# A change to a kernel

A Trainium2 kernel in raw Bass. Each change is traced through the code before it is run; then its result is given, and at the end why.

## The inputs

From the reference program:

~~~python
kernel_name = 'mk_dlrm_tower_d1_rec_r8_5b49fd'
~~~

The reference program's inputs, by name, type and shape:

~~~text
dense_ctx: float32 [512, 16]
ids: int32 [512, 32]
tbl_0: float32 [12500, 64]
tbl_1: float32 [125000, 64]
tbl_2: float32 [1000, 64]
tbl_3: float32 [12500, 64]
tbl_4: float32 [125000, 64]
tbl_5: float32 [1250, 64]
tbl_6: float32 [12500, 64]
tbl_7: float32 [1250, 64]
tbl_8: float32 [12500, 64]
tbl_9: float32 [125000, 64]
tbl_10: float32 [1250, 64]
tbl_11: float32 [1000, 64]
tbl_12: float32 [1000, 64]
tbl_13: float32 [1000, 64]
tbl_14: float32 [12500, 64]
tbl_15: float32 [1000, 64]
tbl_16: float32 [1250, 64]
tbl_17: float32 [1250, 64]
tbl_18: float32 [12500, 64]
tbl_19: float32 [1250, 64]
tbl_20: float32 [12500, 64]
tbl_21: float32 [1000, 64]
tbl_22: float32 [1250, 64]
tbl_23: float32 [1250, 64]
tbl_24: float32 [12500, 64]
tbl_25: float32 [1000, 64]
tbl_26: float32 [1000, 64]
tbl_27: float32 [1000, 64]
tbl_28: float32 [1250, 64]
tbl_29: float32 [1000, 64]
tbl_30: float32 [1000, 64]
tbl_31: float32 [1000, 64]
W_top1: float32 [272, 512]
b_top1: float32 [512]
W_top2: float32 [512, 256]
b_top2: float32 [256]
W_top3: float32 [256, 1]
L0_rec_W0: float32 [128, 1024]
L0_rec_b0: float32 [128]
L0_rec_W1: float32 [128, 2048]
L0_rec_b1: float32 [128]
L0_rec_W2: float32 [128, 2048]
L0_rec_b2: float32 [128]
~~~

## The kernel

This version passes the check below. Lines that stand in the diff are not repeated here, as marked.

~~~python
from contextlib import ExitStack
import concourse.bass as bass
from concourse import mybir
FP32 = mybir.dt.float32
INT32 = mybir.dt.int32
ALU = mybir.AluOpType
ACT = mybir.ActivationFunctionType
B, NF, K = 512, 32, 64
C = 64
P = 128
DENSE = 16
BANK = 512
GROUPS = B // P
TILES = 8
SMP = 2 * TILES
STEPS = B // SMP
IN_GROUP = P // SMP
QUARTERS = 4
FQ = NF // QUARTERS
PAIRS_OF_STEPS = STEPS // 2
LOOKUP_PAIRS = PAIRS_OF_STEPS - QUARTERS
# ... lines 22 to 28 stand in the diff
LOW_B = TOP_B + TOP
X_A2 = LOW_B + LOW
# ... lines 31 to 45 stand in the diff
    with ctx:
        def sb(name, shape, dt=FP32):
            return ctx.enter_context(nc.sbuf_tensor(name, shape, dt))
        def ps(name, shape):
            return ctx.enter_context(nc.psum_tensor(name, shape, FP32))
        def sem(name):
            return ctx.enter_context(nc.semaphore(name))
        XCOLS, PCOLS = GROUPS * NF * C, TILES * COLS
        xp = sb("xp", [P, XCOLS + 2 * PCOLS])
        X_rows = xp[:, 0:XCOLS].rearrange("p (u s) -> p u s", s=C)
        PX = [xp[:, XCOLS + e * PCOLS:XCOLS + (e + 1) * PCOLS].rearrange("p (t c) -> p t c", t=TILES)
              for e in range(2)]
        T_flat = sb("T_sb", [P, SMP * PF * NF])
        T_sb = T_flat[:, :].rearrange("p (h t z y) -> p h t z y", h=2, t=TILES, z=PF)
        PT = sb("PT", [P, SLOTS, BANK])
        E_q = sb("E_q", [P, FQ, K])
        H_sb = sb("H_sb", [P, BANK])
        H_T = sb("H_T", [P, TILES, C])
# ... lines 64 to 71 stand in the diff
        kept = sb("kept", [P, 2, KEEP])
        ident = sb("ident", [P, P])
        ids_0 = sb("ids_0", [P, NF], INT32)
        ids_g = sb("ids_g", [P, NF], INT32)
        Wt1 = sb("Wt1", [P, 2, 512])
        Wt1d = sb("Wt1d", [DENSE, 512])
        Wt2 = sb("Wt2", [P, 4, 256])
# ... lines 79 to 98 stand in the diff
        h2 = T_flat[:, 3072:4096].rearrange("p (m b) -> p m b", m=2)
        y_sb = T_flat[0:1, 4096:4608]
        kept_out = nc.dram_tensor("kept_out", [STEPS, P, KEEP], FP32, kind="Internal").ap()
        psT = ps("psT", [P, 4, BANK])
        psP = ps("psP", [P, 2, BANK])
# ... lines 104 to 111 stand in the diff
        zb_ready = sem("zb_ready")
        w_tr = sem("w_tr")
        w_evac = sem("w_evac")
        first_rows = [sem(f"first_rows{q}") for q in range(QUARTERS)]
        rows_in = sem("rows_in")
# ... lines 117 to 122 stand in the diff
        lot_evac = [sem(f"lot_evac{k}") for k in range(2)]
        p_used = sem("p_used")
        h_evac = sem("h_evac")
        h_tr = sem("h_tr")
        ht_ready = sem("ht_ready")
        t_ready = sem("t_ready")
        a_evac = sem("a_evac")
        b_evac = sem("b_evac")
        mirrored = sem("mirrored")
        g1_kept = sem("g1_kept")
        g0_evac = sem("g0_evac")
        kept_sent = sem("kept_sent")
        kept_free = sem("kept_free")
        turns = sem("turns")
        g2_ready = sem("g2_ready")
# ... lines 138 to 149 stand in the diff
            sp.dma_start(ids_0[:, :], ids[0:P, :]).then_inc(ids0_in, 16)
            sp.dma_start(W1_raw.rearrange("p i z -> p (i z)"), W1).then_inc(w1_in, 16)
# ... lines 152 to 166 stand in the diff
            sp.dma_start(Wt3[:, :], W_top3.rearrange("(a p) o -> p (a o)", p=P),
                         allow_slow_non_contiguous=True).then_inc(small_in, 16)
            sp.dma_start(bt1[:, :], b_top1.rearrange("(m p) -> p m", p=P),
                         allow_slow_non_contiguous=True).then_inc(small_in, 16)
            sp.dma_start(bt2[:, :], b_top2.rearrange("(m p) -> p m", p=P),
                         allow_slow_non_contiguous=True).then_inc(small_in, 16)
            sp.sem_inc(kept_free, 2)
            def send(n, e):
                sp.wait_ge(g1_kept, n + 1)
                sp.dma_start(kept_out[bass.ds(n, 1), :, :].rearrange("a p c -> (a p) c"), kept[:, e, :])\
# ... lines 177 to 187 stand in the diff
        @block.gpsimd
        def _(pool):
            nc.gpsimd.memset(ident[:, :], 0.0).then_inc(identity, 1)
            pool.wait_ge(identity, 1)
            nc.gpsimd.affine_select(out=ident[:, :], in_=ident[:, :], compare_op=ALU.not_equal, fill=1.0,
                                    base=0, pattern=[[-1, P]], channel_multiplier=1).then_inc(identity, 1)
            pool.wait_ge(ids0_in, 16)
            for z in range(NF):
                nc.gpsimd.indirect_dma_start(
                    out=E_0[:, z, :], out_offset=None, in_=tables[z],
                    in_offset=bass.IndirectOffsetOnAxis(ap=ids_0[:, z:z + 1], axis=0),
                ).then_inc(first_rows[z // FQ], 16)
            def lookups(g, q):
                pool.wait_ge(x_tr, QUARTERS * g + q)
                pool.sem_inc(lookups_begun, 1)
                if q == 0:
                    pool.dma_start(ids_g[:, :], ids[bass.ds(g * P, P), :]).then_inc(idsg_in, 16)
                    pool.wait_ge(idsg_in, 16 * g)
                    pool.sem_inc(lookups_begun, 1)
                for z in range(FQ * q, FQ * q + FQ):
                    nc.gpsimd.indirect_dma_start(
                        out=E_q[:, z - FQ * q, :], out_offset=None, in_=tables[z],
                        in_offset=bass.IndirectOffsetOnAxis(ap=ids_g[:, z:z + 1], axis=0),
                    ).then_inc(rows_in, 16)
            with pool.Fori(1, GROUPS) as g:
                for q in range(QUARTERS):
                    lookups(g, q)
        @block.tensor
        def _(pe):
            mm = nc.tensor.matmul
            def transposed_to(out, rows, first, eye):
                n = rows.shape[1]
                return mm(out[first:first + n], rows, eye, start=True, stop=True, tile_position=(0, first))
            def x_transposes(rows, bank):
                for a in range(FQ):
                    for h in range(2):
                        last = transposed_to(psP[:, bank, C * a:C * a + C], rows[:, a, :], C * h,
                                             ident[:, C * h:C * h + C])
                last.then_inc(x_tr, 1)
            def lot_transposes(m, e, c, lot):
                if c:
                    pe.wait_ge(lot_evac[lot], NCH * m + c)
                c0 = WIDE_A + P * c
                for a in range(LOT):
                    last = nc.tensor.transpose(psP[:, lot, P * a:P * a + P],
                                               PX[e][:, lot * LOT + a, c0:c0 + P], ident[:, :])
                last.then_inc(p_tr, 1)
            def h_matmuls(m, e, c):
                k = 2 * c
                for lot in range(2):
                    pe.wait_ge(lot_evac[lot], NCH * m + c + 1)
                for lot in range(2):
                    last = mm(psH[C * lot:C * lot + C, :], W0T[:, c, :],
                              PT[:, (LOTS * e + k + lot) % SLOTS, :],
                              start=(c == 0), stop=(c == NCH - 1), tile_position=(0, C * lot))
                last.then_inc(p_used, 1)
            def h_transposes(m):
                pe.wait_ge(h_evac, m + 1)
                for a in range(LOT):
                    last = nc.tensor.transpose(psT[:, 0, P * a:P * a + P], H_sb[:, P * a:P * a + P],
                                               ident[:, :])
                last.then_inc(h_tr, 1)
            count = [0]
            def next_bank():
                k = count[0]
                count[0] += 1
                if k >= 4:
                    pe.wait_ge(w_evac, k - 3)
# ... lines 256 to 261 stand in the diff
                    for part in range(2):
                        transposed_to(bank[:, P * a:P * a + C], W1_raw[:, 0:C, PF * part + z + a],
                                      C * part, ident[:, 0:C])
# ... lines 265 to 270 stand in the diff
                for a in range(8):
# ... lines 272 to 277 stand in the diff
                for a in range(4):
                    for part in range(2):
                        last = transposed_to(bank[:, P * a:P * a + P], W2_raw[:, 0:C, PF * part + y + a],
                                             C * part, ident[:, :])
                last.then_inc(w_tr, 1)
            bank = next_bank()
            for g in range(GROUPS):
                last = nc.tensor.transpose(bank[0:DENSE, P * g:P * g + P], d_raw[:, g, :], ident[:, :])
            last.then_inc(w_tr, 1)
            pe.wait_ge(w0_sym, 1)
            bank = next_bank()
# ... lines 289 to 308 stand in the diff
                m, f = n + 1, 1 - e
                if lookups:
                    pe.wait_ge(rows_in, 8 * FQ * (n + 2))
                    pe.wait_ge(lot_evac[1], NCH * (n + 1))
                    x_transposes(E_q, 1)
                pe.wait_ge(ht_ready, 2 * (n + 1))
                pe.wait_ge(g0_evac, n + 1)
                for t in range(TILES):
                    if t >= 2:
                        pe.wait_ge(a_evac, TILES * n + t - 1)
                        pe.wait_ge(b_evac, TILES * n + t - 1)
                    if t != 1:
                        pe.sem_inc(turns, 1)
                    for h in range(2):
                        r = slice(C * h, C * h + C)
                        for part, c0 in enumerate((A_FROM, B_FROM)):
                            last = mm(psT[C * part:C * part + C, 2 * (t % 2) + h, 0:TW], H_T[r, t, :],
                                      PX[e][r, t, c0:c0 + TW], start=True, stop=True,
                                      tile_position=(C * h, C * part))
                    last.then_inc(t_ready, 1)
                    if last_step:
                        continue
                    for c in H_AFTER.get(t, ()):
                        h_matmuls(m, f, c)
                    if t in LOTS_AFTER:
                        if t == 0:
                            pe.wait_ge(px_ready, m + 1)
                            if lookups:
# ... lines 337 to 358 stand in the diff
                def g2(count):
                    for z in range(done[0], min(PF, done[0] + count)):
                        if z == E8:
                            pe.wait_ge(mirrored, 2 * (n + 1))
                            pe.sem_inc(turns, 1)
# ... lines 364 to 374 stand in the diff
                g2(PF)
            def pair(r, lookups, last_pair=False):
                step(2 * r, 0, lookups, False)
                step(2 * r + 1, 1, False, last_pair)
            with pe.Fori(0, LOOKUP_PAIRS) as r:
                pair(r, True)
# ... lines 381 to 419 stand in the diff
                last = mm(psH[0:1, :], Wt3[:, a:a + 1], h2[:, a, :], start=(a == 0), stop=(a == 1))
            last.then_inc(y_ready, 1)
        @block.scalar
        def _(act):
            copy = nc.scalar.copy
            k = 0
            def weights():
                act.wait_ge(w_tr, k + 1)
                return psT[:, k % 4, :]
            for z in range(0, PF, 4):
                bank = weights().rearrange("p (a o) -> p a o", a=4)
# ... lines 431 to 438 stand in the diff
                k += 1
            bank = weights()
            for g in range(GROUPS):
                cols = slice(P * g, P * g + P)
                last = copy(dT[:, cols].rearrange("d (n h t) -> d h n t", h=2, t=TILES),
                            bank[0:DENSE, cols].rearrange("d (h n t) -> d h n t", h=2, t=TILES))
# ... lines 445 to 450 stand in the diff
                if not (isinstance(m, int) and m == 0 and c < 2):
                    act.wait_ge(p_used, NCH * m + c - 1)
                copy(PT[:, (LOTS * e + 2 * c + lot) % SLOTS, :], psP[:, lot, :]).then_inc(lot_evac[lot], 1)
            def h_copies(m):
                act.wait_ge(p_used, NCH * (m + 1))
                nc.scalar.activation(H_sb[:, :], psH[:, :], ACT.Identity, bias=b0_col[:, :])\
                    .then_inc(h_evac, 1)
                act.wait_ge(h_tr, m + 1)
                for lot in range(2):
                    copy(H_T[:, LOT * lot:LOT * lot + LOT, :],
                         psT[:, 0, :].rearrange("p (a l i) -> p a l i", l=2, i=C)[:, :, lot, :])\
                        .then_inc(ht_ready, 1)
            for c in range(NCH):
                for lot in range(2):
                    lot_copy(0, 0, c, lot)
            h_copies(0)
            act.sem_inc(g2_evac, 1)
            def step(n, e, last_step):
                act.wait_ge(g2_ready, n + 1)
                act.wait_ge(kept_free, n + 1)
                G1 = kept[:, e, 0:G1COLS].rearrange("p (z h t) -> p h t z", z=PF, h=2)
                own, other = slice(C, P), slice(0, C)
                for t in range(TILES):
                    act.wait_ge(t_ready, TILES * n + t + 1)
                    pair = psT[own, 2 * (t % 2):2 * (t % 2) + 2, :]
                    cross = pair[:, :, 0:CROSS].rearrange("p h (z y) -> p h z y", z=E8)
                    low0 = CROSS + TOP
                    copy(T_sb[other, :, t, E8:PF, PF:NF], cross)
                    copy(T_sb[own, :, t, :, E8:PF], cross.rearrange("p h z y -> p h y z"))
                    copy(T_sb[own, :, t, 0:E8, PF:NF],
                         pair[:, :, CROSS:low0].rearrange("p h (z y) -> p h z y", z=E8))
                    copy(T_sb[own, :, t, E8:PF, PF + E8:NF],
                         pair[:, :, low0:low0 + LOW].rearrange("p h (z y) -> p h z y", z=E8))
                    copy(G1[own, :, t, :], pair[:, :, TW - PF:TW]).then_inc(b_evac, 1)
                    if not last_step and t in LOTS_AFTER:
                        lot_copy(n + 1, 1 - e, LOTS_AFTER[t], 1)
                if not last_step:
                    h_copies(n + 1)
                act.wait_ge(g2_ready, n + 2)
                copy(G2_sb[:, :, bass.ds(n * SMP, SMP)],
                     psG[:, 0:SMP * PF].rearrange("p (s y) -> p y s", y=PF)).then_inc(g2_evac, 1)
            with act.Fori(0, PAIRS_OF_STEPS - 1) as r:
                for e in range(2):
                    step(2 * r + e, e, False)
# ... lines 495 to 510 stand in the diff
            for m in range(2):
                nc.scalar.activation(h2[:, m, :], psP[:, m, :], ACT.Relu, bias=bt2[:, m:m + 1])\
                    .then_inc(h2_evac, 1)
            act.wait_ge(y_ready, 1)
            for g in range(GROUPS):
                cols = slice(P * g, P * g + P)
                last = copy(y_sb[:, cols].rearrange("o (h n t) -> o h n t", h=2, t=TILES),
                            psH[0:1, cols].rearrange("o (n h t) -> o h n t", h=2, t=TILES))
            last.then_inc(y_evac, 1)
        @block.vector
# ... lines 521 to 527 stand in the diff
                out = W0_sym[:, col - WIDE_A:col - WIDE_A + nz * width].rearrange("p (z y) -> p z y", z=nz)
                out = out[:, :, width - ny:width] if folded else out[:, :, 0:ny]
                a = w0[:, z:z + nz, y:y + ny]
                if folded:
                    return tt(out, a, w0[:, y:y + ny, z:z + nz].rearrange("p y z -> p z y"), ALU.add)
                return cp(out, a)
            weights_of(WIDE_A, 0, E8, 0, E8, False, NF)
            weights_of(WIDE_A, 0, E8, E8, NF - E8, True, NF)
            weights_of(LOW_A, E8, E8, E8, E8, False, E8)
            weights_of(CR, E8, E8, PF, PF, True, PF)
# ... lines 538 to 572 stand in the diff
                dve.wait_ge(p_used, NCH * m + c - 1)
                cp(PT[:, (LOTS * e + 2 * c) % SLOTS, :], psP[:, 0, :]).then_inc(lot_evac[0], 1)
            def step(n, e, last_step):
                dve.wait_ge(g2_ready, n + 1)
                dve.wait_ge(kept_free, n + 1)
                G1 = kept[:, e, 0:G1COLS].rearrange("p (z h t) -> p h t z", z=PF, h=2)
                own, other = slice(0, C), slice(C, P)
                for t in range(TILES):
                    dve.wait_ge(t_ready, TILES * n + t + 1)
                    pair = psT[own, 2 * (t % 2):2 * (t % 2) + 2, :]
                    wide = pair[:, :, PF:PF + WIDE].rearrange("p h (z y) -> p h z y", z=E8)
                    cp(T_sb[own, :, t, 0:E8, :], wide)
                    cp(T_sb[other, :, t, :, 0:E8], wide[:, :, :, PF:NF].rearrange("p h z y -> p h y z"))
                    cp(T_sb[own, :, t, E8:PF, E8:PF],
                       pair[:, :, PF + WIDE:TW].rearrange("p h (z y) -> p h z y", z=E8))
                    cp(G1[own, :, t, :], pair[:, :, 0:PF]).then_inc(a_evac, 1)
                    if not last_step and t in LOTS_AFTER:
                        lot_copy(n + 1, 1 - e, LOTS_AFTER[t])
                dve.wait_ge(a_evac, TILES * (n + 1))
                dve.wait_ge(b_evac, TILES * (n + 1))
                T = T_flat[:, :].rearrange("p (s z y) -> p s z y", s=SMP, z=PF)
                for part in range(2):
                    r = slice(C * part, C * part + C)
                    y0, y1, y2 = PF * part, PF * part + E8, PF * part + PF
# ... lines 597 to 604 stand in the diff
            def pair(r, lookups, more):
                first_row = dve.snap(((r + 1) // QUARTERS) * NF) if more else 0
                first_tile = dve.snap(((r + 1) % QUARTERS) * 2 * TILES) if more else 0
                for e in range(2):
                    if lookups and e == 0:
                        dve.wait_ge(x_tr, QUARTERS + r + 1)
                        x_copy(1, X_rows[:, bass.ds((r + QUARTERS) * FQ, FQ), :])
                    step(2 * r + e, e, e == 1 and not more)
                    if more:
                        if lookups and e == 0:
                            dve.wait_ge(x_evac, QUARTERS + r + 1)
                        products(e, first_row, first_tile + TILES * e)
                    kept_done(2 * r + e)
            with dve.Fori(0, LOOKUP_PAIRS) as r:
                pair(r, True, True)
            with dve.Fori(LOOKUP_PAIRS, PAIRS_OF_STEPS - 1) as r:
                pair(r, False, True)
            pair(PAIRS_OF_STEPS - 1, False, False)
_TABLES = [f"tbl_{f}" for f in range(NF)]
_INS = ["dense_ctx", "ids", *_TABLES, "W_top1", "b_top1", "W_top2", "b_top2", "W_top3",
        "L0_rec_W0", "L0_rec_b0", "L0_rec_W1", "L0_rec_b1", "L0_rec_W2", "L0_rec_b2"]
def kernel(**inputs):
    import numpy as _np
    import concourse.bacc as _bacc
    from concourse import mybir as _mybir
    from concourse.bass_utils import run_bass_kernel_spmd as _run
    nc = _bacc.Bacc("TRN2", target_bir_lowering=False, num_devices=1)
    arrays, aps = {}, {}
    for name in _INS:
        a = _np.ascontiguousarray(inputs[name])
        arrays[f"in_{name}"] = a
        aps[name] = nc.dram_tensor(f"in_{name}", a.shape, _mybir.dt.from_np(a.dtype), kind="ExternalInput").ap()
    y = nc.dram_tensor("y", [B, 1], _mybir.dt.float32, kind="ExternalOutput").ap()
    dlrm_tower(nc, aps["dense_ctx"], aps["ids"], [aps[t] for t in _TABLES],
               aps["W_top1"], aps["b_top1"], aps["W_top2"], aps["b_top2"], aps["W_top3"],
               aps["L0_rec_W0"], aps["L0_rec_b0"], aps["L0_rec_W1"], aps["L0_rec_b1"],
               aps["L0_rec_W2"], aps["L0_rec_b2"], y)
    r = _run(nc, [arrays], core_ids=[0])
    return r.results[0]["y"]
~~~

## The check

Each version is built for the chip and then run in the instruction-level simulator with its race detector on. The run must end, and the outputs must be finite and agree with the reference within bounds. A version can fail by a data race, a semaphore race, a deadlock, NaN or inf, wrong values, a read of memory that it has not written, or a refusal by the build. The simulator fills memory that was never written with NaN and refuses most reads of bytes that still belong to an earlier tile. The race detector takes semaphore waits and drains, with what follows from them, as order. Queue order serves between TensorE's matmuls and transposes, except in the row-tile case below; on another engine it does not order a compute instruction's write after an earlier compute instruction's read, whatever the distance. It also counts as data races, when nothing orders them, two engines on one PSUM bank and 32-partition quadrant, reads included; two matmuls from different row tiles of one tiling mode into one bank and quadrant; and two Pool instructions in which different Q7 cores both read or both write the same 16 partitions, the cores being counted from each operand's start partition. A wait on an engine's compute instruction covers its earlier compute instructions. Most reads of SBUF or PSUM bytes last written under another tensor's name are refused, padding included.

## Change 1, to the kernel above

~~~diff
--- before.py
+++ after.py
@@ -22,7 +22,8 @@
 PF = NF // 2
 E8 = PF // 2
 WIDE, TOP, LOW, CROSS = E8 * NF, E8 * PF, E8 * E8, E8 * PF
-WIDE_A = NF
+ONE, X_ALL = 0, 1
+WIDE_A = X_ALL + NF
 LOW_A = WIDE_A + WIDE
 CR = LOW_A + LOW
 TOP_B = CR + CROSS
@@ -31,15 +32,21 @@
 COLS = X_A2 + PF
 PAIRCOLS = X_A2 - WIDE_A
 TW = PF + WIDE + LOW
-A_FROM, B_FROM = PF, CR
+A_FROM, B_FROM = X_ALL + PF, CR
+BLOCKS = ((WIDE_A, 0, E8, 0, NF), (LOW_A, E8, E8, E8, E8), (CR, E8, E8, PF, PF),
+          (TOP_B, PF, E8, PF, PF), (LOW_B, PF + E8, E8, PF + E8, E8))
 NCH = PAIRCOLS // P
 LOT = 4
 LOTS = 2 * NCH
 LOTS_AFTER = {0: 0, 1: 1, 3: 2, 4: 3, 6: 4}
 H_AFTER = {2: (0,), 4: (1,), 5: (2,), 7: (3, 4)}
+H1_ORDER = (2, 3, 0, 1)
 SLOTS = 4
-G1COLS, G0COLS = PF * SMP, NF * SMP // 4
+NS = 1 + NF
+G1COLS, G0COLS = PF * SMP, NS * SMP // 4
 KEEP = G1COLS + G0COLS
+EARLY_GROUPS = GROUPS - 1
+EARLY = EARLY_GROUPS * NF * C // KEEP
 def dlrm_tower(nc, dense_ctx, ids, tables, W_top1, b_top1, W_top2, b_top2, W_top3,
                W0, b0, W1, b1, W2, b2, y_out):
     ctx = ExitStack()
@@ -64,8 +71,9 @@
         W1c = sb("W1c", [P, PF, C])
         W1h = sb("W1h", [P, PF, C])
         W2c = sb("W2c", [P, PF, P])
-        W0z = sb("W0z", [P, NF, C])
-        b1_k = sb("b1_k", [P, 2, C])
+        W0z = sb("W0z", [P, NF, 2, C])
+        V_T = sb("V_T", [P, 4, P])
+        b1_all = sb("b1_all", [P, C])
         W0T = sb("W0T", [P, NCH, C])
         G2_flat = sb("G2_sb", [P, PF * B])
         G2_sb = G2_flat[:, :].rearrange("p (y b) -> p y b", y=PF)
@@ -79,20 +87,22 @@
         Wt3 = sb("Wt3", [P, 2])
         dT = sb("dT", [DENSE, B])
         b0_col = sb("b0_col", [P, 1])
-        zb = sb("zb", [P, 2])
-        zb64 = sb("zb64", [P, 2])
+        zb = sb("zb", [P, 3])
+        zb64 = sb("zb64", [P, 3])
         bt1 = sb("bt1", [P, 4])
         bt2 = sb("bt2", [P, 2])
-        raw = XCOLS
-        W0_raw = xp[:, raw:raw + 1024].rearrange("p (i z) -> p i z", z=NF)
-        W1_raw = xp[:, raw + 1024:raw + 3072].rearrange("p (i z) -> p i z", z=NF)
-        W2_raw = xp[:, raw + 3072:raw + 5120].rearrange("p (i z) -> p i z", z=NF)
-        W0_sym = xp[0:C, raw + 5120:raw + 5120 + PAIRCOLS]
-        d_raw = xp[:, raw + 5888:raw + 5888 + GROUPS * DENSE].rearrange("p (g d) -> p g d", g=GROUPS)
+        W0_raw = T_flat[:, 0:1024].rearrange("p (i z) -> p i z", z=NF)
+        W1_raw = T_flat[:, 1024:3072].rearrange("p (i z) -> p i z", z=NF)
+        W2_raw = T_flat[:, 3072:5120].rearrange("p (i z) -> p i z", z=NF)
+        W2_b1 = T_flat[:, 5120:7168].rearrange("p (i z) -> p i z", z=NF)
+        W0_sym = T_flat[0:C, 7168:7168 + PAIRCOLS]
+        d_raw = T_flat[:, 7808:7808 + GROUPS * DENSE].rearrange("p (g d) -> p g d", g=GROUPS)
+        V_raw = T_flat[:, 7936:7936 + NF]
         E_0 = G2_flat[:, 0:NF * K].rearrange("p (z k) -> p z k", z=NF)
         G01 = xp[:, 0:STEPS * KEEP].rearrange("p (n c) -> p n c", n=STEPS)
         G1_all = G01[:, :, 0:G1COLS].rearrange("p n (z s) -> p n z s", z=PF)
-        G0_all = G01[:, :, G1COLS:KEEP].rearrange("p n (y c) -> p n y c", y=NF)
+        S_all = G01[:, :, G1COLS:G1COLS + SMP // 4]
+        G0_all = G01[:, :, G1COLS + SMP // 4:KEEP].rearrange("p n (y c) -> p n y c", y=NF)
         zA = T_flat[:, 0:512]
         zB = T_flat[:, 512:1024]
         h1 = T_flat[:, 1024:3072].rearrange("p (m b) -> p m b", m=4)
@@ -104,8 +114,10 @@
         psH = ps("psH", [P, BANK])
         psG = ps("psG", [P, BANK])
         small_in = sem("small_in")
+        b1_in = sem("b1_in")
         w0_in, w1_in, w2_in = sem("w0_in"), sem("w1_in"), sem("w2_in")
-        b1_zeroed = sem("b1_zeroed")
+        zeroed = sem("zeroed")
+        v_products, v_raw = sem("v_products"), sem("v_raw")
         ids0_in, idsg_in = sem("ids0_in"), sem("idsg_in")
         identity = sem("identity")
         w0_sym = sem("w0_sym")
@@ -117,6 +129,7 @@
         lookups_begun = sem("lookups_begun")
         x_tr = sem("x_tr")
         x_evac = sem("x_evac")
+        blocks_0 = sem("blocks_0")
         px_ready = sem("px_ready")
         px_used = sem("px_used")
         p_tr = sem("p_tr")
@@ -138,12 +151,12 @@
         g2_evac = sem("g2_evac")
         g01_in = sem("g01_in")
         z0_ready, z1_ready, z2_ready = sem("z0_ready"), sem("z1_ready"), sem("z2_ready")
-        z_evac = sem("z_evac")
+        za_evac, zb_evac = sem("za_evac"), sem("zb_evac")
         h1_ready, h1_evac = sem("h1_ready"), sem("h1_evac")
         h2_ready, h2_evac = sem("h2_ready"), sem("h2_evac")
         y_ready, y_evac, y_sent = sem("y_ready"), sem("y_evac"), sem("y_sent")
-        W_BANKS = 4 + 4 + 4 + 2
-        SMALL = 13
+        W_BANKS = 4 + 4 + 4 + 3
+        SMALL = 14
         block = ctx.enter_context(nc.Block())
         @block.sync
         def _(sp):
@@ -152,15 +165,12 @@
             sp.dma_start(W0_raw.rearrange("p i z -> p (i z)"), W0).then_inc(w0_in, 16)
             sp.dma_start(W2_raw.rearrange("p i z -> p (i z)"), W2).then_inc(w2_in, 16)
             sp.dma_start(d_raw, dense_ctx.rearrange("(g p) d -> p g d", p=P)).then_inc(w2_in, 16)
-            sp.wait_ge(b1_zeroed, 1)
-            for h in range(2):
-                sp.dma_start(b1_k[C * h:C * h + C, h, :], b1[0:C].unsqueeze(0).broadcast_to([C, C]))\
-                  .then_inc(small_in, 16)
-            for lot in range(2):
-                sp.dma_start(b0_col[C * lot:C * lot + C, :], b0[0:C].unsqueeze(1)).then_inc(small_in, 16)
-            sp.dma_start(zb[0:C, 0:1], b0[C:P].unsqueeze(1)).then_inc(small_in, 16)
-            sp.dma_start(zb[C:P, 0:1], b1[C:P].unsqueeze(1)).then_inc(small_in, 16)
-            sp.dma_start(zb[:, 1:2], b2.unsqueeze(1)).then_inc(small_in, 16)
+            sp.dma_start(b1_all[:, :], b1[0:C].unsqueeze(0).broadcast_to([P, C])).then_inc(b1_in, 16)
+            for r in (slice(0, C), slice(C, P)):
+                sp.dma_start(b0_col[r, :], b0[0:C].unsqueeze(1)).then_inc(small_in, 16)
+                sp.dma_start(zb[r, 0:1], b0[C:P].unsqueeze(1)).then_inc(small_in, 16)
+                sp.dma_start(zb[r, 1:2], b1[C:P].unsqueeze(1)).then_inc(small_in, 16)
+            sp.dma_start(zb[:, 2:3], b2.unsqueeze(1)).then_inc(small_in, 16)
             sp.dma_start(Wt1[:, :, :], W_top1[0:2 * P, :].rearrange("(a p) n -> p a n", p=P)).then_inc(small_in, 16)
             sp.dma_start(Wt1d[:, :], W_top1[2 * P:2 * P + DENSE, :]).then_inc(small_in, 16)
             sp.dma_start(Wt2[:, :, :], W_top2.rearrange("(a p) n -> p a n", p=P)).then_inc(small_in, 16)
@@ -177,11 +187,23 @@
                   .then_inc(kept_sent, 16)
                 sp.wait_ge(kept_sent, 16 * (n + 1))
                 sp.sem_inc(kept_free, 1)
-            with sp.Fori(0, PAIRS_OF_STEPS) as r:
+            def fetch(n0, n1):
+                sp.dma_start(G01[:, n0:n1, :], kept_out[n0:n1].rearrange("n p c -> p n c")).then_inc(g01_in, 16)
+            early_pairs = EARLY_GROUPS * QUARTERS
+            with sp.Fori(0, early_pairs) as r:
                 for e in range(2):
                     send(2 * r + e, e)
-            sp.wait_ge(px_used, STEPS)
-            sp.dma_start(G01, kept_out.rearrange("n p c -> p n c")).then_inc(g01_in, 16)
+            sp.wait_ge(px_ready, 2 * early_pairs)
+            fetch(0, EARLY)
+            with sp.Fori(early_pairs, PAIRS_OF_STEPS - 1) as r:
+                for e in range(2):
+                    send(2 * r + e, e)
+            send(STEPS - 2, 0)
+            sp.wait_ge(px_ready, STEPS)
+            sp.wait_ge(px_used, STEPS - 1)
+            fetch(EARLY, STEPS - 1)
+            send(STEPS - 1, 1)
+            fetch(STEPS - 1, STEPS)
             sp.wait_ge(y_evac, 1)
             sp.dma_start(y_out.rearrange("b o -> o b"), y_sb).then_inc(y_sent, 16)
             sp.wait_ge(y_sent, 16)
@@ -256,6 +278,11 @@
                 return psT[:, k % 4, :]
             pe.wait_ge(identity, 2)
             pe.wait_ge(w1_in, 16)
+            def rows_to_xt(q):
+                pe.wait_ge(first_rows[q], 16 * FQ)
+                if q >= 2:
+                    pe.wait_ge(x_evac, q - 1)
+                x_transposes(E_0[:, FQ * q:FQ * q + FQ, :], q % 2)
             for z in range(0, PF, 4):
                 bank = next_bank()
                 for a in range(4):
@@ -265,6 +292,7 @@
                         last = transposed_to(bank[:, P * a + C:P * a + P],
                                              W1_raw[:, 0:C, PF * (1 - part) + z + a], C * part, ident[:, C:P])
                 last.then_inc(w_tr, 1)
+            rows_to_xt(0)
             pe.wait_ge(w0_in, 16)
             for y in range(0, NF, 8):
                 bank = next_bank()
@@ -272,6 +300,7 @@
                     for j in range(4):
                         last = transposed_to(bank[:, C * a:C * a + C], W0_raw[:, :, y + a], NF * j, ident[:, C:P])
                 last.then_inc(w_tr, 1)
+            rows_to_xt(1)
             pe.wait_ge(w2_in, 32)
             for y in range(0, PF, 4):
                 bank = next_bank()
@@ -289,20 +318,23 @@
             for c in range(NCH):
                 last = nc.tensor.transpose(bank[:, C * c:C * c + C], W0_sym[:, P * c:P * c + P], ident[0:C, 0:C])
             last.then_inc(w_tr, 1)
-            for q in range(QUARTERS):
-                pe.wait_ge(first_rows[q], 16 * FQ)
-                if q >= 2:
-                    pe.wait_ge(x_evac, q - 1)
-                x_transposes(E_0[:, FQ * q:FQ * q + FQ, :], q % 2)
+            rows_to_xt(2)
+            pe.wait_ge(v_raw, 1)
+            bank = next_bank()
+            for j in range(4):
+                last = transposed_to(bank[:, 0:P], V_raw, NF * j, ident[:, :])
+            last.then_inc(w_tr, 1)
+            rows_to_xt(3)
             pe.wait_ge(w_evac, W_BANKS)
-            pe.wait_ge(px_ready, 1)
             for c in range(NCH):
+                pe.wait_ge(blocks_0, (1, 1, 2, 3, 4)[c])
                 for lot in range(2):
                     lot_transposes(0, 0, c, lot)
                 if c:
                     h_matmuls(0, 0, c - 1)
             h_matmuls(0, 0, NCH - 1)
             h_transposes(0)
+            pe.wait_ge(px_ready, 1)
             pe.wait_ge(small_in, 16 * SMALL)
             pe.sem_inc(g2_ready, 1)
             def step(n, e, lookups, last_step):
@@ -337,22 +369,16 @@
                                 pe.wait_ge(x_evac, QUARTERS + n // 2 + 1)
                         for lot in range(2):
                             lot_transposes(m, f, LOTS_AFTER[t], lot)
-                G = psG[:, 0:SMP * PF].rearrange("p (h t y) -> p h t y", h=2, t=TILES)
-                def bias_and_g0():
+                def g0():
                     pe.wait_ge(g2_evac, n + 1)
-                    pe.sem_inc(turns, 1)
-                    for h in range(2):
-                        for part in range(2):
-                            mm(G[C * part:C * part + C, h], b1_k[:, h, :], PX[e][:, :, PF * part:PF * part + PF],
-                               start=(h == 0), stop=False, tile_position=(0, C * part))
                     pe.wait_ge(a_evac, TILES * (n + 1))
                     pe.wait_ge(b_evac, TILES * (n + 1))
                     g2(1)
                     for t in range(TILES):
                         for h in range(2):
-                            x = PX[e][C * h:C * h + C, t, 0:NF]
+                            x = PX[e][C * h:C * h + C, t, ONE:ONE + NS]
                             j, q = t % 4, t // 4
-                            last = mm(psT[NF * j:NF * j + NF, 2 + h, NF * q:NF * q + NF], x, x,
+                            last = mm(psT[NF * j:NF * j + NF, 2 + h, NS * q:NS * q + NS], x[:, 1:], x,
                                       start=True, stop=True, tile_position=(C * h, NF * j))
                     last.then_inc(px_used, 1)
                 done = [0]
@@ -364,11 +390,11 @@
                         for part in range(2):
                             last = mm(psG[C * part:C * part + C, 0:SMP * PF], W1c[:, z, :],
                                       T_sb[:, :, :, z, PF * part:PF * part + PF].rearrange("p h t y -> p (h t) y"),
-                                      start=False, stop=(z == PF - 1), tile_position=(0, C * part))
+                                      start=(z == 0), stop=(z == PF - 1), tile_position=(0, C * part))
                         done[0] = z + 1
                         if z == PF - 1:
                             last.then_inc(g2_ready, 1)
-                bias_and_g0()
+                g0()
                 if not last_step:
                     g2(2)
                     h_transposes(m)
@@ -381,39 +407,49 @@
             with pe.Fori(LOOKUP_PAIRS, PAIRS_OF_STEPS - 1) as r:
                 pair(r, False)
             pair(PAIRS_OF_STEPS - 1, False, True)
-            def z0_products(y):
-                for j in range(4):
-                    r = slice(NF * j, NF * j + NF)
-                    last = mm(psT[0:C, j, 0:P].rearrange("p (n c) -> p n c", n=STEPS),
-                              W0z[r, y, :], G0_all[r, :, y, :],
-                              start=(y == 0), stop=(y == NF - 1), tile_position=(NF * j, 0))
-                return last
             pe.wait_ge(g2_evac, STEPS + 1)
-            for y in range(PF // 2):
-                last2 = mm(psH[:, :], W2c[:, y, :], G2_sb[:, y, :], start=(y == 0), stop=False)
-            pe.wait_ge(g01_in, 16)
+            for y in range(PF):
+                mm(psH[:, :], W2c[:, y, :], G2_sb[:, y, :], start=(y == 0), stop=False)
+            pe.wait_ge(g01_in, 16 * 3)
+            for j in range(4):
+                last = mm(psH[:, j:B:4].rearrange("p (n c) -> p n c", n=STEPS), V_T[:, j, :],
+                          S_all, start=False, stop=(j == 3))
+            last.then_inc(z2_ready, 1)
             for z in range(PF):
-                last1 = mm(psP[C:P, 0, :].rearrange("p (n s) -> p n s", n=STEPS), W1h[:, z, :],
-                           G1_all[:, :, z, :], start=(z == 0), stop=(z == PF - 1), tile_position=(0, C))
-                for y in (2 * z, 2 * z + 1):
-                    last0 = z0_products(y)
-                if z % 2:
-                    y = PF // 2 + z // 2
-                    last2 = mm(psH[:, :], W2c[:, y, :], G2_sb[:, y, :], start=False, stop=(y == PF - 1))
-            last0.then_inc(z0_ready, 1)
-            last1.then_inc(z1_ready, 1)
-            last2.then_inc(z2_ready, 1)
-            pe.wait_ge(z_evac, 6)
-            for m in range(4):
+                for half in range(2):
+                    n0 = STEPS // 2 * half
+                    last = mm(psP[C * half:C * half + C, 0, 0:B // 2].rearrange("p (n s) -> p n s", s=SMP),
+                              W1h[:, z, :], G1_all[:, n0:n0 + STEPS // 2, z, :],
+                              start=(z == 0), stop=(z == PF - 1), tile_position=(0, C * half))
+            last.then_inc(z1_ready, 1)
+            for y in range(NF):
+                for g in range(2):
+                    r = slice(C * g, C * g + C)
+                    last = mm(psT[:, g, 0:P].rearrange("p (n c) -> p n c", n=STEPS),
+                              W0z[r, y, :, :].rearrange("p j o -> p (j o)"), G0_all[r, :, y, :],
+                              start=(y == 0), stop=(y == NF - 1), tile_position=(C * g, 0))
+            last.then_inc(z0_ready, 1)
+            def h1_parts(m, first):
                 cols = slice(P * m, P * m + P)
-                mm(psT[:, m, :], Wt1[:, 0, cols], zA, start=True, stop=False)
-                mm(psT[:, m, :], Wt1[:, 1, cols], zB, start=False, stop=False)
-                mm(psT[:, m, :], Wt1d[:, cols], dT[:, :], start=False, stop=True).then_inc(h1_ready, 1)
-            for a in range(4):
-                pe.wait_ge(h1_evac, a + 1)
+                if first:
+                    mm(psT[:, m, :], Wt1[:, 1, cols], zB, start=True, stop=False)
+                    mm(psT[:, m, :], Wt1d[:, cols], dT[:, :], start=False, stop=False)
+                else:
+                    mm(psT[:, m, :], Wt1[:, 0, cols], zA, start=False, stop=True).then_inc(h1_ready, 1)
+            pe.wait_ge(zb_evac, 1)
+            for m in (2, 3):
+                h1_parts(m, True)
+            pe.wait_ge(za_evac, 6)
+            for m in (2, 3):
+                h1_parts(m, False)
+            for m in (0, 1):
+                h1_parts(m, True)
+                h1_parts(m, False)
+            for k, a in enumerate(H1_ORDER):
+                pe.wait_ge(h1_evac, k + 1)
                 for m in range(2):
                     last = mm(psP[:, m, :], Wt2[:, a, P * m:P * m + P], h1[:, a, :],
-                              start=(a == 0), stop=(a == 3))
+                              start=(k == 0), stop=(k == 3))
             last.then_inc(h2_ready, 1)
             pe.wait_ge(h2_evac, 2)
             for a in range(2):
@@ -431,8 +467,13 @@
                 copy(W1c[:, z:z + 4, :], bank[:, :, 0:C])
                 copy(W1h[:, z:z + 4, :], bank[:, :, C:P]).then_inc(w_evac, 1)
                 k += 1
+            act.wait_ge(zeroed, 1)
             for y in range(0, NF, 8):
-                copy(W0z[:, y:y + 8, :], weights().rearrange("p (a o) -> p a o", a=8)).then_inc(w_evac, 1)
+                bank = weights().rearrange("p (a o) -> p a o", a=8)
+                for j in range(4):
+                    r = slice(NF * j, NF * j + NF)
+                    last = copy(W0z[r, y:y + 8, j % 2, :], bank[r])
+                last.then_inc(w_evac, 1)
                 k += 1
             for y in range(0, PF, 4):
                 copy(W2c[:, y:y + 4, :], weights().rearrange("p (a o) -> p a o", a=4)).then_inc(w_evac, 1)
@@ -445,6 +486,12 @@
             last.then_inc(w_evac, 1)
             k += 1
             copy(W0T[:, :, :], weights()[:, 0:C * NCH].rearrange("p (c i) -> p c i", i=C)).then_inc(w_evac, 1)
+            k += 1
+            bank = weights()
+            for j in range(4):
+                r = slice(NF * j, NF * j + NF)
+                last = copy(V_T[r, j, :], bank[r, 0:P])
+            last.then_inc(w_evac, 1)
             act.wait_ge(small_in, 16 * SMALL)
             def lot_copy(m, e, c, lot):
                 act.wait_ge(p_tr, LOTS * m + 2 * c + lot + 1)
@@ -495,16 +542,22 @@
             step(STEPS - 2, 0, False)
             step(STEPS - 1, 1, True)
             act.wait_ge(zb_ready, 1)
+            ident_plus = ACT.Identity
+            act.wait_ge(z2_ready, 1)
+            nc.scalar.activation(zB, psH[:, :], ident_plus, bias=zb64[:, 2:3]).then_inc(zb_evac, 1)
+            act.wait_ge(z1_ready, 1)
+            for half in range(2):
+                r = slice(C * half, C * half + C)
+                cols = slice(B // 2 * half, B // 2 * half + B // 2)
+                nc.scalar.activation(zA[C:P, cols], psP[r, 0, 0:B // 2], ident_plus,
+                                     bias=zb64[r, 1:2]).then_inc(za_evac, 1)
             act.wait_ge(z0_ready, 1)
             for j in range(4):
-                nc.scalar.activation(zA[0:C, j:B:4], psT[0:C, j, 0:P], ACT.Identity,
-                                     bias=zb64[0:C, 0:1]).then_inc(z_evac, 1)
-            act.wait_ge(z1_ready, 1)
-            nc.scalar.activation(zA[C:P, :], psP[C:P, 0, :], ACT.Identity, bias=zb64[C:P, 0:1]).then_inc(z_evac, 1)
-            act.wait_ge(z2_ready, 1)
-            nc.scalar.activation(zB, psH[:, :], ACT.Identity, bias=zb64[:, 1:2]).then_inc(z_evac, 1)
-            for m in range(4):
-                act.wait_ge(h1_ready, m + 1)
+                r = slice(C * (j % 2), C * (j % 2) + C)
+                nc.scalar.activation(zA[0:C, j:B:4], psT[r, j // 2, 0:P], ident_plus,
+                                     bias=zb64[r, 0:1]).then_inc(za_evac, 1)
+            for k, m in enumerate(H1_ORDER):
+                act.wait_ge(h1_ready, k + 1)
                 nc.scalar.activation(h1[:, m, :], psT[:, m, :], ACT.Relu, bias=bt1[:, m:m + 1])\
                     .then_inc(h1_evac, 1)
             act.wait_ge(h2_ready, 1)
@@ -521,7 +574,8 @@
         def _(dve):
             tt = nc.vector.tensor_tensor
             cp = nc.vector.tensor_copy
-            nc.vector.memset(b1_k[:, :, :], 0.0).then_inc(b1_zeroed, 1)
+            nc.vector.memset(V_T[:, :, :], 0.0)
+            nc.vector.memset(W0z[:, :, :, :], 0.0).then_inc(zeroed, 1)
             dve.wait_ge(w0_in, 16)
             w0 = W0_raw[0:C, :, :]
             def weights_of(col, z, nz, y, ny, folded, width):
@@ -538,35 +592,46 @@
             weights_of(TOP_B, PF, E8, PF, E8, False, PF)
             weights_of(TOP_B, PF, E8, PF + E8, E8, True, PF)
             weights_of(LOW_B, PF + E8, E8, PF + E8, E8, False, E8).then_inc(w0_sym, 1)
+            dve.wait_ge(w2_in, 32)
+            dve.wait_ge(b1_in, 16)
+            tt(W2_b1, W2_raw, b1_all[:, :].unsqueeze(2).broadcast_to([P, C, NF]), ALU.mult).then_inc(v_products, 1)
+            dve.wait_ge(v_products, 1)
+            nc.vector.tensor_reduce(V_raw, W2_b1.rearrange("p i z -> p z i"), mybir.AxisListType.X, ALU.add)\
+                .then_inc(v_raw, 1)
             dve.wait_ge(small_in, 16 * SMALL)
             nc.vector.tensor_scalar_mul(zb64[:, :], zb[:, :], float(K)).then_inc(zb_ready, 1)
             def x_copy(bank, out):
                 cp(out, psP[:, bank, :].rearrange("p (a s) -> p a s", a=FQ)).then_inc(x_evac, 1)
+            def xt(first_row, first_tile, z, n):
+                return X_rows[:, bass.ds(first_row + z, n), bass.ds(first_tile, TILES)]\
+                    .rearrange("p z t -> p t z")
+            def outer(e, first_row, first_tile, block, y0, ny):
+                col, z, nz, y, width = block
+                return tt(PX[e][:, :, col:col + nz * width]
+                          .rearrange("p t (z y) -> p t z y", z=nz)[:, :, :, y0 - y:y0 - y + ny],
+                          xt(first_row, first_tile, z, nz).unsqueeze(3).broadcast_to([P, TILES, nz, ny]),
+                          xt(first_row, first_tile, y0, ny).unsqueeze(2).broadcast_to([P, TILES, nz, ny]),
+                          ALU.mult)
+            def x_of(e, first_row, first_tile):
+                cp(PX[e][:, :, X_ALL:X_ALL + NF], xt(first_row, first_tile, 0, NF))
+                return cp(PX[e][:, :, X_A2:COLS], xt(first_row, first_tile, 0, PF))
             def products(e, first_row, first_tile):
-                def xt(z, n):
-                    return X_rows[:, bass.ds(first_row + z, n), bass.ds(first_tile, TILES)]\
-                        .rearrange("p z t -> p t z")
-                def outer(col, z, nz, y, ny):
-                    tt(PX[e][:, :, col:col + nz * ny].rearrange("p t (z y) -> p t z y", z=nz),
-                       xt(z, nz).unsqueeze(3).broadcast_to([P, TILES, nz, ny]),
-                       xt(y, ny).unsqueeze(2).broadcast_to([P, TILES, nz, ny]), ALU.mult)
-                cp(PX[e][:, :, 0:NF], xt(0, NF))
-                cp(PX[e][:, :, X_A2:COLS], xt(0, PF))
-                outer(WIDE_A, 0, E8, 0, NF)
-                outer(LOW_A, E8, E8, E8, E8)
-                outer(CR, E8, E8, PF, PF)
-                outer(TOP_B, PF, E8, PF, PF)
-                z, nz, col = PF + E8, E8, LOW_B
-                tt(PX[e][:, :, col:col + LOW].rearrange("p t (z y) -> p t z y", z=nz),
-                   xt(z, nz).unsqueeze(3).broadcast_to([P, TILES, nz, nz]),
-                   xt(z, nz).unsqueeze(2).broadcast_to([P, TILES, nz, nz]), ALU.mult).then_inc(px_ready, 1)
+                for block in BLOCKS:
+                    outer(e, first_row, first_tile, block, block[3], block[4])
+                x_of(e, first_row, first_tile).then_inc(px_ready, 1)
+            for e in range(2):
+                nc.vector.memset(PX[e][:, :, ONE:ONE + 1], 1.0)
             for q in range(QUARTERS):
                 dve.wait_ge(x_tr, q + 1)
                 x_copy(q % 2, X_rows[:, FQ * q:FQ * q + FQ, :])
-            dve.wait_ge(x_evac, QUARTERS)
+                dve.wait_ge(x_evac, q + 1)
+                for block in BLOCKS:
+                    if block[3] <= FQ * q < block[3] + block[4]:
+                        last = outer(0, 0, 0, block, FQ * q, FQ)
+                        if q == QUARTERS - 1:
+                            last.then_inc(blocks_0, 1)
+            x_of(0, 0, 0).then_inc(px_ready, 1)
             dve.sem_inc(g0_evac, 1)
-            dve.wait_ge(w_tr, W_BANKS)
-            products(0, 0, 0)
             products(1, 0, TILES)
             def lot_copy(m, e, c):
                 dve.wait_ge(p_tr, LOTS * m + 2 * c + 1)
@@ -597,8 +662,8 @@
                     cp(T[r, :, E8:PF, y0:y1], T[r, :, 0:E8, y1:y2].rearrange("p s z y -> p s y z"))\
                         .then_inc(mirrored, 1)
                 dve.wait_ge(px_used, n + 1)
-                cp(kept[:, e, G1COLS:KEEP].rearrange("p (y h q) -> p h q y", y=NF, h=2),
-                   psT[:, 2:4, 0:2 * NF].rearrange("p h (q y) -> p h q y", y=NF)).then_inc(g0_evac, 1)
+                cp(kept[:, e, G1COLS:KEEP].rearrange("p (y h q) -> p h q y", y=NS, h=2),
+                   psT[:, 2:4, 0:2 * NS].rearrange("p h (q y) -> p h q y", y=NS)).then_inc(g0_evac, 1)
             def kept_done(n):
                 dve.wait_ge(g0_evac, n + 2)
                 dve.sem_inc(g1_kept, 1)
~~~

### Trace

1. The diff in order, without judgement.
- Constants: `ONE`, `X_ALL=1`, columns shifted by one, `BLOCKS`, `H1_ORDER`, `NS=33`, `EARLY`.
- SBUF: `W0z` becomes [P,32,2,64]; `V_T` and `b1_all` are new, `b1_k` goes; `zb` and `zb64` get three columns.
- The raw weights move from `xp` to `T_flat`; `S_all` is added and `G0_all` re-cut.
- Semaphores: `b1_in`, `zeroed`, `v_products`, `v_raw`, `blocks_0`, `za_evac`, `zb_evac`; `W_BANKS` 15, `SMALL` 14.
- Sync: new bias loads, and three `fetch` calls in place of one.
- TensorE: `rows_to_xt` interleaved with the weight transposes, a `V_raw` bank, `blocks_0` waits, `bias_and_g0` becomes `g0`, new tail.
- ScalarE: `W0z` and `V_T` copies, new tail.
- VectorE: memsets, `W2_b1`, `V_raw`, a blockwise first product, 33-wide G0 copies.

2. Columns. WIDE, TOP, LOW and CROSS are 256, 128, 64 and 128. `WIDE_A`=33, `LOW_A`=289, `CR`=353, `TOP_B`=481, `LOW_B`=609, `X_A2`=673, `COLS`=689. `TW`=336, so part A reads 17..352 and part B reads 353..688. Both windows fit. PAIRCOLS is 640 and NCH is 5, as before.

3. Space. Bytes per partition: xp 19216*4=76864; T_sb 32768; PT 8192; E_q, H_sb and H_T 6144; W1c and W1h 8192; W2c 8192; W0z 16384; V_T 2048; b1_all 256; W0T 1280; G2 32768; kept 3104; ident 512; ids 256; Wt1 4096; Wt1d 2048; Wt2 4096; Wt3 8; dT 2048; other small columns 52. The total is 209308. The Trainium skill's SBUF page gives about 208 KiB usable, 212992 bytes. It fits with some 3.6 KiB left, which small alignment of about two dozen tensors does not exhaust.

4. Raw weights in `T_flat`. The regions are 0..1024, ..3072, ..5120, ..7168, W0_sym to 7808, d_raw 7808..7872 and V_raw 7936..7968, inside 8192 columns. They carry the one tensor's name. Could step 0 overwrite them while still being read? The T_sb copies wait on `t_ready`, issued by TensorE after all its raw transposes and after `pe.wait_ge(v_raw, 1)`, which covers the earlier VectorE reads. Closed.

5. The small loads. SMALL goes from 13 to 14. Are there 14 increments of `small_in`? Count the old program first: the `b1_k` loop gives 2, the `b0_col` loop 2, and three `zb` loads 3, so 7. Then `Wt1`, `Wt1d`, `Wt2`, `Wt3`, `bt1` and `bt2` give 6. The total is 13, matching the old constant.

6. Now the new program. `b1_all` ends in `.then_inc(b1_in, 16)`, so it does not count. The loop `for r in (slice(0, C), slice(C, P)):` runs twice with three loads, `b0_col[r, :]`, `zb[r, 0:1]` and `zb[r, 1:2]`: 6. `zb[:, 2:3]` adds 1, giving 7. The same six later loads bring 13. The sum is 13*16=208.

7. Can another line supply the fourteenth? On sync, the earlier loads go to `ids0_in`, `w1_in`, `w0_in` and `w2_in`. The later ones go to `kept_sent`, `g01_in` and `y_sent`. On Pool, the DMAs use `first_rows`, `idsg_in` and `rows_in`. The omitted sync lines 152..166 and 177..187 are wholly covered by hunks. No printed line clears or otherwise raises `small_in`. The value stops at 208.

8. Who waits for 16*14=224? VectorE: `dve.wait_ge(small_in, 16 * SMALL)` before `zb64`. ScalarE: the same wait after the `V_T` copies. TensorE: the same before `pe.sem_inc(g2_ready, 1)`. Each needs a value that is never reached.

9. Follow the start. VectorE does the memsets, the W0_sym copies, `W2_b1`, `V_raw`, then stops at 208 < 224. Its `x_copy` lies after that wait. TensorE runs `rows_to_xt(0)` and `rows_to_xt(1)`, and at `rows_to_xt(2)` meets `pe.wait_ge(x_evac, 1)`. `x_evac` is incremented only by VectorE's `x_copy`, so TensorE stops there. ScalarE drains the banks made so far, then waits on `w_tr` for the V bank, which TensorE never reaches. Sync stops in its first `send` on `g1_kept`. Pool stops in `lookups` at `pool.wait_ge(x_tr, QUARTERS * g + q)` for g=1, which needs 4, with `x_tr` at 2. Every engine is blocked.

10. Could something else fail in this prefix?
- `W0z` copies follow `act.wait_ge(zeroed, 1)`, whose increment also covers the earlier `V_T` memset.
- `W2_b1` waits for `w2_in` 32 and `b1_in` 16, and the reduce waits for `v_products`, which the Trainium skill's VectorE page calls for on a same-engine read after write.
- The operands are [P,64,32] with a broadcast on the last axis; the product is fp32 SBUF with both inputs starting at partition 0.
- `rows_to_xt(0)` and `(1)` write psP banks 0 and 1, untouched by others. The weight banks in psT are guarded by `w_evac`.
- W1 gives 4 banks, W0 4, W2 4, then dT, W0T and V: 15, so `W_BANKS` agrees.
No race or illegal operand shows before the stall.

11. The remaining places, briefly. EARLY = 6144//388 = 15, so the first fetch fills columns 0..5819, below group 3 at 6144, after `px_ready` 24, that is, the products of steps 0..23. The second fills 5820..12027 after `px_ready` 32 and `px_used` 31. The last fills 12028..12415, and PX[1] starts at 13704. kept_out rows are sent before being fetched, and TensorE waits for 48 from three fetches. These close, but are never reached.

12. The one fault found is certain on every schedule: three engines' programs demand 224 of a semaphore that thirteen DMAs raise to 208. VectorE meets it first, and the rest queue up behind it. The build has nothing printed to object to. The forecast is a deadlock in the simulator during set-up, before step 0.

Verdict before the run: it deadlocks (chance of passing: 3 in 100).

### Result

The version deadlocked.

~~~text
DeadlockException: Deadlock detected!
simulate(): machine quiescent with 56 timeline(s) still parked — deadlock:
  core 0 I-2172: parked on SemWait { wait: SyncWait { sync_type: semaphore, id: 113, ant_name: Some("w_tr"), wait_mode: sem_ge_imm, wait_value: Some(15), wait_reg: None }, receive_overhead_ns: 8 }
  core 0 I-2631: parked on SemWait { wait: SyncWait { sync_type: semaphore, id: 100, ant_name: Some("small_in"), wait_mode: sem_ge_imm, wait_value: Some(224), wait_reg: None }, receive_overhead_ns: 7 }
[cut]
~~~

## Trying a fix

Steps 5 to 9 found it: the message's `small_in` wait for 224 is 16*14, against the 208 that thirteen loads supply, and its `w_tr` wait for 15 is ScalarE's for the V bank. The message is cut. Correcting `SMALL` mends all three waits, with no load missing.

~~~diff
--- before.py
+++ after.py
@@ -157,5 +157,5 @@
         y_ready, y_evac, y_sent = sem("y_ready"), sem("y_evac"), sem("y_sent")
         W_BANKS = 4 + 4 + 4 + 3
-        SMALL = 14
+        SMALL = 13
         block = ctx.enter_context(nc.Block())
         @block.sync
~~~

All thirteen loads raise `small_in` to 208, which every wait then requests, so VectorE reaches `x_copy` and releases TensorE. No space or data movement changes. The risk is a second fault behind the stall: `blocks_0` reaches 4, `za_evac` 6 and `g01_in` 48 as waited, and the fetched columns clear the live `X_rows` and `PX`, so a pass is likely. Chance of passing: 90 in 100.

The patched version passed the check.

The pass confirms that 208 releases every `small_in` wait and that no second fault in the changed lines fails the check; the patched version was not run on a chip. The patch cures the fault: all thirteen loads are still awaited and no order is added. It takes back one constant and gives up no overlap and no other part of the change. No other printed count needs mending.

## Why change 1 failed

The rule is arithmetic from the code: a wait above the sum of all increments never ends. Before the change the constant and the thirteen loads agreed, and that agreement was the only protection. Regrouping the bias loads kept the number of loads that raise `small_in`, since the added `b1_all` load raises `b1_in`, while the constant rose by one. A chip would hang too: the Trainium skill's page on debugging hangs lists unsatisfiable semaphore waits as a cause. Not run on a chip.

The trace in hindsight. The forecast was right. Steps 5 to 8 decided it, and step 9's chain agrees with both printed waits. Recounting the columns, the 209308 bytes, the 15 weight banks and `EARLY` = 15 gives the same values. The pass of the patched version settles the doubts in steps 3, 4, 10 and 11 as far as the check goes; the trace named no second fault.

To carry over. When a change regroups the DMAs that share one completion semaphore or edits the constant its waits use, count the increments with loops unrolled, leaving out any load moved to another semaphore, and compare with the awaited value.
